# A change to a kernel

A Trainium2 kernel in raw Bass. Each change is traced through the code before it is run; then its result is given, and at the end why.

## The inputs

From the reference program:

~~~python
kernel_name = 'mk_seq_postln_d1_jaxref_r8_f2b1ae'
~~~

The reference program's inputs, by name, type and shape:

~~~text
L0_attn_hidden_states: float32 [2, 512, 512]
L0_attn_w_in: float32 [1284, 512]
L0_attn_conv_w: float32 [768, 4]
L0_attn_conv_b: float32 [768]
L0_attn_A_log: float32 [4]
L0_attn_D: float32 [4]
L0_attn_dt_bias: float32 [4]
L0_attn_w_out: float32 [512, 512]
L0_attn_ln1_w: float32 [512]
L0_attn_ln2_w: float32 [512]
L0_attn_gate_w: float32 [1792, 512]
L0_attn_up_w: float32 [1792, 512]
L0_attn_down_w: float32 [512, 1792]
L0_ffn_w_gate: float32 [1376, 512]
L0_ffn_w_up: float32 [1376, 512]
L0_ffn_w_down: float32 [512, 1376]
~~~

## The kernel

This version passes the check below. Parts that the changes do not touch are left out, as marked.

~~~python
from contextlib import ExitStack
import numpy as np
import concourse.bass as bass
from concourse import mybir
F32 = mybir.dt.float32
F32R = mybir.dt.float32r
BF16 = mybir.dt.bfloat16
FP8 = mybir.dt.float8e4
ALU = mybir.AluOpType
ACT = mybir.ActivationFunctionType
P = 128
NB, L, D = 2, 512, 512
KD = D // P
NC = L // P
NT = NB * NC
H = 4
NX = 2 + H
NZ = H
TAPS = 4
FM = 1792 // P
I = 1376
FF = -(-I // P)
NIN = (NX + NZ) // 2
EPS = 1e-5
RAW = 2 * KD * P
SCAN_ACT = 6
FILL = 8
NPRE = 11
def build_schedule():
    steps, loads = [], []
    def load(kind, *which):
        loads.append((kind, *which))
        return ("load", len(loads) - 1)
    def scan_parts(b):
        parts = []
        for r in range(NC + 2):
            state = [("state", b, r - 1)] if 1 <= r <= NC else []
            enter = [("chunk", b, r)] if r < NC else []
            norm = [("norm2", b, r - 2)] if r >= 2 else []
            decay = [("decay", b, r)] if r < NC else []
            if r + 1 < NC:
                decay.append(("until", b, r + 1))
            leave = [("outproj", b, r - 1)] if 1 <= r <= NC else []
            turn = [("turn2", b, r - 2)] if r >= 2 else []
            parts += [([], state + enter, norm), (decay, turn + leave, [])]
        return parts
    steps += [("norm1", t) for t in range(NC)]
    steps += [("turn1", 0), ("turn1", 1), ("prepare",), ("turn1", 2), ("turn1", 3), load("in", 0)]
    steps += [("norm1", 4), ("norm1", 5), ("dt", 0), load("in", 1), ("norm1", 6), ("norm1", 7)]
    steps.append(load("in", 2))
    parts = scan_parts(0)
    for j in range(NX + NZ):
        before, after, last = parts.pop(0) if j >= NX + NZ - 2 else ([], [], [])
        steps += before + [("inproj", 0, j)]
        if j in (0, 2):
            steps.append(load("in", 3 + j // 2))
        if j == 6:
            steps.append(("until", 0, 0))
        if 1 <= j <= NC:
            steps.append(("turn1", NC + j - 1))
        if 2 <= j < NX + 2:
            steps.append(("silu", 0, j - 2))
        if j in (5, 6):
            steps.append(load("out", j - 5))
        if j == NX + NZ - 2:
            steps.append(("dt", 1))
        if j == NX + NZ - 1:
            steps.append(("dtturn", 1))
        steps += after + [("conv", 0, j)] + last
        if j == 5:
            steps.append(("dtturn", 0))
    sums = [("sumgu", f) for f in range(FF)] + [("sumdn", p) for p in range(FF // 2 + 1)]
    later = scan_parts(1)
    for j in range(NX + NZ):
        before, after, last = parts.pop(0)
        if j >= NX + NZ - 2:
            early, middle, _ = later.pop(0)
            before, after = before + early, after + middle
        convolve = j < NX and j % 2 == 1
        steps += before + ([("conv", 1, j - 1)] if convolve else []) + [("inproj", 1, j)] + after
        steps += ([("conv", 1, j)] if convolve else []) + last
        if j in (2, 4, 6):
            steps += [("silu", 1, j - 2), ("silu", 1, j - 1)]
        if j in (0, 1, 2, 3, 5, 7):
            steps.append(load(*sums.pop(0)))
        if j >= NX + NZ - 2:
            steps.append(load("ga", j - (NX + NZ - 2)))
        if j == NX:
            steps.append(("until", 1, 0))
    assert not parts
    for s in range(NX + NZ):
        before, after, last = later.pop(0)
        first, second = [("p1", s)], [("p2", s - 1)] if s >= 1 else []
        turned = [c for kind, *_, c in after if kind == "turn2"]
        if s == NX + NZ - 1:
            steps += before + first + after + [("thigh", NC - 1), ("tlow", NC - 1)] + second + [("gsplit", 0)]
        elif s == SCAN_ACT:
            steps += before + second + after + first + last
        elif s == 0:
            steps += before + after + first + last
        elif turned and s < NX + NZ - 3:
            steps += before + first + [("turn2", 1, *turned), ("thigh", *turned)] + second
            steps += [step for step in after if step[0] != "turn2"] + [("tlow", *turned)] + last
        else:
            steps += before + first
            for step in after:
                steps.append(step)
                if step[0] == "turn2":
                    steps.append(("thigh", step[2]))
            steps += second + [("tlow", c) for c in turned] + last
        if s + 2 < NPRE:
            steps.append(load("ga", s + 2))
        if s in (0, 2, 4, 6):
            steps.append(load(*sums.pop(0)))
        if s == NX + NZ - 2:
            steps.append(load("gb", 0))
    steps += [("p1", NPRE - 1), ("p2", NPRE - 2), load("gb", 1), ("p2", NPRE - 1)]
    assert not later and NPRE == NX + NZ + 1
    tern = [("qgu", f) for f in range(FF)] + [("qdn", p) for p in range(FF // 2 + 1)]
    def ternary():
        which = tern.pop(0)
        halves = 1 if which == ("qdn", FF // 2) and FF % 2 else 2
        return [load(*which)], [("quant", which, i) for i in range(halves)]
    filler = {1: NPRE, 3: NPRE + 1, 5: NPRE + 2}
    halves = []
    for f in range(FM):
        steps.append(("p6", f))
        if f >= 1:
            steps += [("m1", f - 1), ("p4", f - 1)]
        if f + 1 < FM:
            steps.append(("gsplit", f + 1))
        if f + 2 < FM:
            steps.append(load("gb", f + 2))
        if f == FM - 1:
            steps.append(load("dn", 0))
        if f + 1 in filler:
            steps.append(load("ga", filler[f + 1]))
        steps.append(("p5", f))
        if f == FM - 1:
            steps += [("act", 0, 0), ("act", 0, 1)]
        if f in filler:
            steps.append(("p1", filler[f]))
        steps.append(("p7", f))
        if f < NPRE:
            steps.append(("silu0", f))
        steps.append(("p3", f))
        if f in filler:
            steps.append(("p2", filler[f]))
        if sums:
            steps.append(load(*sums.pop(0)))
        if f == 7:
            steps.append(("scales",))
        if f in (8, 10, 12):
            loads_now, halves = ternary()
            steps += loads_now
        if f >= 8:
            steps.append(halves.pop(0))
    steps += [("p4", FM - 1), load("dn", 1), ("m1", FM - 1)]
    for f in range(FM):
        if f % 2 == 0 and f // 2 + 2 < FM // 2:
            steps.append(load("dn", f // 2 + 2))
# ... lines 162 to 185 left out
    for b in range(NB):
        for f in range(FF):
# ... lines 188 to 193 left out
                steps.append(("qcvdn", dn_wide.pop(0)))
            if f >= 1:
                steps.append(("inter", b, f - 1))
            if tern and f in (2, 4):
                loads_now, halves = ternary()
                steps += loads_now
            if b == 0 and halves:
# ... lines 201 to 209 left out
SCHEDULE, LOADS = build_schedule()
RAW_SLOTS = 3
DN_EARLY = 9
GA_SLOTS = 3
A22_SLOTS = 3
ACT_SLOTS = 4
WARM_UP = 30
KEEP_WARM = {1: 11, 2: 8, 3: 9}
IN_ON_DVE = 2
INPROJ = [n for n, w in enumerate(LOADS) if w[0] == "in"]
SPLITS = [n for n, w in enumerate(LOADS) if w[0] == "out"]
PRODUCTS = [s for s in SCHEDULE if s[0] in ("p1", "p2", "p3", "p4", "p5", "p6", "p7")]
# ... lines 222 to 224 left out
        kind, at = s[0], s[1:]
# ... lines 226 to 231 left out
        elif kind in ("p6", "p3"):
# ... lines 233 to 239 left out
        elif kind in ("turn1", "ln1t", "scales", "dtturn"):
# ... lines 241 to 245 left out
        elif kind in ("outproj", "turn2", "ffndown"):
# ... lines 247 to 250 left out
JOBS_A, JOBS_B = psum_jobs()
JOB_A, JOB_B = {j: n for n, j in enumerate(JOBS_A)}, {j: n for n, j in enumerate(JOBS_B)}
BY_PRODUCTS = ("al", "p3", "p5", "p6", "p74")
DONE_A = [j for j in JOBS_A if j[0] not in BY_PRODUCTS]
DONE_B = [j for j in JOBS_B if j[0] not in BY_PRODUCTS]
def layer_kernel(nc, hidden, w_in, w_dt, conv_w, conv_b, a_log, d_skip, dt_bias, w_out, ln1_w, ln2_w,
                 w_gu, w_dn, f_gu, f_dn, out):
    with ExitStack() as ctx:
        def sb(name, shape, dt=F32, scope=ctx):
            return scope.enter_context(nc.sbuf_tensor(name, shape, dt))
        def sem(name):
            return ctx.enter_context(nc.semaphore(name))
        x = sb("x", [P, NT, D])
        xT_h = sb("xT_h", [P, KD, NB * L], F32R)
        xT_l = sb("xT_l", [P, KD, NB * L], F32R)
# ... lines 266 to 278 left out
        rstd = sb("rstd", [P, 4 * NT])
# ... lines 280 to 295 left out
        def overlay(*tiles):
            scope, end, made = ExitStack(), 0, []
            for name, offset, shape, dt in tiles:
                if offset > end:
                    sb(f"up_to_{name}", [P, (offset - end) // 4], F32, scope)
                made.append(sb(name, shape, dt, scope))
                end = offset + int(np.prod(shape[1:])) * {F32: 4, F32R: 4, BF16: 2, FP8: 1}[dt]
            scope.close()
            return made
# ... lines 305 to 317 left out
        xn, ln1_sb, wdt = overlay(("xn", 61440, [P, NT, D], F32), ("ln1_sb", 77824, [P, D], F32),
                                  ("wdt", 79872, [P, KD, P], F32R))
        tT_h, tT_l, alpha, act, beta, a22, wsum, u_t, v_t, c12, q8 = overlay(
            ("tT_h", 0, [P, 3, 2, L], F32R), ("tT_l", 12288, [P, 3, 2, L], F32R),
            ("alpha", 24576, [P, GA_SLOTS, 2, L], F32R), ("act", 36864, [P, FM, 2, L], F32),
            ("beta", 94208, [P, 2, 2, RAW], F32R), ("a22", 110592, [P, A22_SLOTS, 2, 2 * P], F32R),
            ("wsum", 116736, [P, 2, RAW], F32), ("u_t", 124928, [P, 2, L], F32), ("v_t", 129024, [P, L], F32),
            ("c12", 131072, [P, L], F32), ("q8", 133120, [P, FF, RAW], FP8))
# ... lines 326 to 333 left out
        psA = ctx.enter_context(nc.psum_tensor("psA", [P, 4, 512], F32))
        psB = ctx.enter_context(nc.psum_tensor("psB", [P, 4, 512], F32))
# ... lines 336 to 353 left out
        b_done = sem("b_done")
        a_free = [sem(f"a_free{i}") for i in range(4)]
        b_free = [sem(f"b_free{i}") for i in range(4)]
        sq_ready = sem("sq_ready")
        rstd_ready = sem("rstd_ready")
        nrm_ready = sem("nrm_ready")
        xTh_ready = sem("xTh_ready")
        aexp_ready = sem("aexp_ready")
        dte_in = sem("dte_in")
        dte_out = sem("dte_out")
# ... lines 364 to 407 left out
        dve_chain = sem("dve_chain")
        pool_chain = sem("pool_chain")
        def bank_a(job):
            return psA[:, JOB_A[job] % 4, :]
        def bank_b(job):
            return psB[:, JOB_B[job] % 4, :]
        def freed_a(job):
            return a_free[JOB_A[job] % 4], JOB_A[job] // 4 + 1
        def freed_b(job):
            return b_free[JOB_B[job] % 4], JOB_B[job] // 4 + 1
        def done_a(job):
            return a_done, DONE_A.index(job) + 1
        def done_b(job):
            return b_done, DONE_B.index(job) + 1
        def done_p(kind, f):
            return p_done, PRODUCTS.index((kind, f)) + 1
        def bank_of(job):
            return bank_a(job) if job in JOB_A else bank_b(job)
        def freed(job):
            return freed_a(job) if job in JOB_A else freed_b(job)
        def completed(job):
            return done_a(job) if job in JOB_A else done_b(job)
        def turned_b1(c):
            return bank_b(("turn2", 1, c)).rearrange("p (k q) -> p k q", k=KD)
        def heads(tile):
            return tile.rearrange("p (h q) -> p h q", h=H)
        def chunk(c):
            return slice(c * P, (c + 1) * P)
        def load_number(*load):
            return LOADS.index(load)
        def split_count(*load):
            return SPLITS.index(load_number(*load)) + 1
        def in_split(i):
            return (in_low_ready, i + 1) if i < IN_ON_DVE else (in_low_late, i + 1 - IN_ON_DVE)
        def dn_place(f):
            if f >= DN_EARLY:
                return dn_late, f - DN_EARLY
            return dn_early, (f + 6) % 8 if f < 8 else f
        def dn_tile(f):
            tile, slot = dn_place(f)
            return tile[:, slot, 0, :], tile[:, slot, 1, :]
        def dn_parts(p):
            (tile, slot), (other, _) = dn_place(2 * p), dn_place(2 * p + 1)
            if tile is other:
                return [(slice(0, RAW), tile[:, slot:slot + 2, 0, :], tile[:, slot:slot + 2, 1, :])]
            return [(slice(0, D), tile[:, slot:slot + 1, 0, :], tile[:, slot:slot + 1, 1, :]),
                    (slice(D, RAW), other[:, 0:1, 0, :], other[:, 0:1, 1, :])]
        def dn_place_free(p):
            if p == 0:
                return done_p("p2", FM - 1)
            if p == 1:
                return done_p("p5", FM - 1)
            return freed_a(("p74", FM - 1))
        def by_tile(columns):
            return columns.rearrange("p (t d) -> p t d", d=D)
        def raw_arrived(eng, n):
            eng.wait_ge(raw_loaded[n % RAW_SLOTS], 16 * (n // RAW_SLOTS + 1))
        def split_parts(n):
            kind, *at = LOADS[n]
            if kind == "in":
                return win_h[:, at[0], :], win_l[:, at[0], :]
            return wout_h[:, at[0], :], wout_l[:, at[0], :]
        def down_used(n):
            b, f = divmod(n, FM)
            if f == FM - 1:
                return completed(("down", b, NC - 1))
            return act_free, (FM - 1) * b + f + 1
        TERN = [n for n, w in enumerate(LOADS) if w[0] in ("qgu", "qdn")]
        SUMS = [n for n, w in enumerate(LOADS) if w[0] in ("sumgu", "sumdn")]
        TURNS = [s for s in SCHEDULE if s[0] in ("turn1", "ln1t") or s[:2] == ("turn2", 0)]
        NORMS = [s for s in SCHEDULE if s[0] in ("norm1", "outproj", "ln1", "ln2")]
        N_CONST = 16 * 6
        def norm_number(step):
            return NORMS.index(step)
        def tile_of(step):
            return step[1] if len(step) == 2 else NC * step[1] + step[2]
# ... lines 484 to 498 left out
        def sum_parts(n):
            return 2 if LOADS[n][0] == "sumgu" else down_width(LOADS[n][1]) // D
        def down_width(p):
            return RAW if 2 * p + 1 < FF else D
# ... lines 503 to 505 left out
            def load_x(t):
                sp.dma_start(x[:, t, :], hidden[t]).then_inc(x_loaded[t], 16)
# ... lines 508 to 536 left out
        def _(pool):
            chain = [0]
            def link(ins):
                chain[0] += 1
                ins.then_inc(pool_chain, 1)
                pool.wait_ge(pool_chain, chain[0])
            def reciprocal_deviation(step, mean_square, factor):
                i = norm_number(step)
                link(nc.gpsimd.tensor_scalar(var[:, i:i + 1], mean_square, factor, EPS, ALU.mult, ALU.add))
                nc.gpsimd.tensor_tensor(rstd[:, i:i + 1], var[:, i:i + 1], minus_half[:], ALU.pow)\
                    .then_inc(rstd_ready, 1)
# ... lines 548 to 561 left out
            def prepare():
                pool.wait_ge(consts_loaded, N_CONST)
                pool.wait_ge(wdt_ready, 2)
                nc.gpsimd.tensor_tensor(wdt[:, :, H:2 * H], wdt_raw[:], wdt[:, :, 0:H].bitcast(F32), ALU.subtract)\
                    .then_inc(wdt_ready, 1)
                nc.gpsimd.tensor_tensor(heads(diag_d[:]), ident[:].unsqueeze(1).to_broadcast([P, H, P]),
                                        dskip_sb[:].unsqueeze(2).to_broadcast([P, H, P]), ALU.mult)\
                    .then_inc(diag_ready, 1)
            def low_part_of_input(n):
                high, low = split_parts(n)
                pool.wait_ge(in_high_ready, INPROJ.index(n) + 1)
                raw_arrived(pool, n)
                nc.gpsimd.tensor_tensor(low, raw[:, n % RAW_SLOTS, :], high.bitcast(F32), ALU.subtract)\
                    .then_inc(in_low_late, 1)
            def weight_sums(n):
                f = LOADS[n][1]
                raw_arrived(pool, n)
                if f == 0:
                    pool.wait_ge(*done_b(("outproj", NB - 1, NC - 1)))
                a11, a12, a21, a22_raw = (raw[:, n % RAW_SLOTS, 2 * P * i:2 * P * (i + 1)] for i in range(4))
                s3, s4, s2, s1 = (wsum[:, f % 2, 2 * P * i:2 * P * (i + 1)] for i in range(4))
                link(nc.gpsimd.tensor_tensor(s1, a21, a22_raw, ALU.add))
                nc.gpsimd.tensor_tensor(s2, s1, a11, ALU.subtract).then_inc(wsum_ready, 1)
                nc.gpsimd.tensor_tensor(s3, a11, a21, ALU.subtract)
                pool.wait_ge(wsum_ready, 2 * f + 1)
                nc.gpsimd.tensor_tensor(s4, a12, s2, ALU.subtract).then_inc(wsum_ready, 1)
            def low_parts_of_sums(f):
                for i, cols in enumerate((slice(RAW // 2, RAW), slice(0, RAW // 2))):
                    pool.wait_ge(gb_high, 2 * f + i + 1)
                    nc.gpsimd.tensor_tensor(beta[:, f % 2, 1, cols], wsum[:, f % 2, cols],
                                            beta[:, f % 2, 0, cols].bitcast(F32), ALU.subtract).then_inc(gb_low, 1)
            def up_to_query(t):
                b, c = t // NC, t % NC
                pool.wait_ge(dt_ready, b + 1)
                if t >= 1:
                    last = ((t - 1) // NC, (t - 1) % NC)
                    pool.wait_ge(*done_b(("csb" if last[1] > 0 else "seg", *last)))
                for to, part in ((until_h, adt_h), (until_l, adt_l)):
                    nc.gpsimd.tensor_tensor(
                        heads(to[:]), tri[:].unsqueeze(1).to_broadcast([P, H, P]),
                        part[:, b, H * c:H * c + H].bitcast(F32).unsqueeze(2).to_broadcast([P, H, P]),
                        ALU.mult).then_inc(until_ready, 1)
                if t >= 1:
                    pool.wait_ge(dt_taken, t)
                nc.gpsimd.tensor_tensor(heads(dt_until[:]), tri[:].unsqueeze(1).to_broadcast([P, H, P]),
                                        dtT[:, b, H * c:H * c + H].unsqueeze(2).to_broadcast([P, H, P]), ALU.mult)\
                    .then_inc(dt_until_ready, 1)
            for step in SCHEDULE:
                kind, at = step[0], step[1:]
                if kind == "load" and LOADS[at[0]][0] == "out":
                    n = at[0]
                    high, low = split_parts(n)
                    pool.wait_ge(high_ready, SPLITS.index(n) + 1)
                    raw_arrived(pool, n)
                    nc.gpsimd.tensor_tensor(low, raw[:, n % RAW_SLOTS, :], high.bitcast(F32), ALU.subtract)\
# ... lines 617 to 621 left out
                elif kind == "norm1":
                    pool.wait_ge(sq_ready, at[0] + 1)
                    reciprocal_deviation(step, sq[:, at[0]:at[0] + 1], 1.0 / D)
                elif kind == "prepare":
                    prepare()
                elif kind == "load" and at[0] in INPROJ[IN_ON_DVE:]:
                    low_part_of_input(at[0])
                elif kind == "until":
                    up_to_query(tile_of(step))
                elif kind == "decay":
                    b, c = at
                    t = NC * b + c
                    if c < NC - 1:
                        i = (NC - 1) * b + c
                        pool.wait_ge(wend_ready, i + 1)
                        pool.wait_ge(*freed_b(("xb", b, c)))
                        if i >= 1:
                            before = (b, c - 1) if c else (b - 1, NC - 2)
                            pool.wait_ge(*done_b(("st", *before)))
                        nc.gpsimd.tensor_tensor(heads(xs[:]), xnbn[:, 0:P].unsqueeze(1).to_broadcast([P, H, P]),
                                                wend[:, t % 2, :].unsqueeze(2).to_broadcast([P, H, P]), ALU.mult)\
                            .then_inc(xs_ready, 1)
                    if c > 0:
                        i = (NC - 1) * b + c - 1
                        pool.wait_ge(*freed_b(("csb", b, c)))
                        pool.wait_ge(xbc_ready, NX * (b + 1))
                        nc.gpsimd.tensor_tensor(heads(ecs[:]), heads(ecs[:]), xbc[b][:, 2:NX, chunk(c)], ALU.mult)\
                            .then_inc(cs_scaled, 1)
                    pool.wait_ge(*freed_b(("cb", b, c)))
                    pool.wait_ge(diag_ready, 1)
                    nc.gpsimd.tensor_tensor(decay[:], decay[:], diag_d[:], ALU.add).then_inc(att_ready, 1)
                elif kind == "outproj":
                    t = tile_of(step)
                    i = NT + t
                    pool.wait_ge(sq_ready, i + 1)
                    reciprocal_deviation(step, sq[:, i:i + 1], 1.0 / D)
                    pool.wait_ge(*freed_b(step))
# ... lines 659 to 672 left out
        def _(s):
            def prepare():
                s.wait_ge(consts_loaded, N_CONST)
                s.wait_ge(wdt_ready, 1)
                nc.scalar.activation(wdt[:, :, 0:H], wdt_raw[:], ACT.Copy).then_inc(wdt_ready, 1)
                nc.scalar.activation(aneg[:], alog_sb[:], ACT.Exp).then_inc(aexp_ready, 1)
            sums = 0
            for step in SCHEDULE:
# ... lines 681 to 709 left out
                elif kind == "load" and LOADS[at[0]][0] == "ga":
# ... lines 711 to 715 left out
                    else:
                        s.wait_ge(*done_p("p2", f - GA_SLOTS))
                    nc.scalar.activation(alpha[:, f % GA_SLOTS, 0, :], raw[:, n % RAW_SLOTS, 0:KD * P], ACT.Copy)\
                        .then_inc(ga_high, 1)
                elif kind == "load" and LOADS[at[0]][0] == "gb":
# ... lines 721 to 723 left out
                    if f < A22_SLOTS:
                        s.wait_ge(*done_b(("outproj", NB - 1, NC - 1)))
                    else:
                        s.wait_ge(*done_p("p4", f - A22_SLOTS))
                    nc.scalar.activation(a22[:, f % A22_SLOTS, 0, :], raw[:, n % RAW_SLOTS, RAW - 2 * P:RAW], ACT.Copy)\
                        .then_inc(a22_high, 1)
# ... lines 730 to 741 left out
                        .then_inc(sq_ready, 1)
                elif kind == "prepare":
                    prepare()
                elif kind == "thigh":
                    c = at[0]
                    s.wait_ge(t_ready, 2 * c + 1)
                    nc.scalar.activation(tT_h[:, 0:2, :, chunk(c)], t_f[:, 0:2], ACT.Copy).then_inc(t_high, 1)
                    s.wait_ge(t_ready, 2 * c + 2)
                    nc.scalar.activation(xT_h[:, 0:2, chunk(NC + c)], t_f[:, 3], ACT.Copy)
                    nc.scalar.activation(xT_h[:, 2:4, chunk(NC + c)], turned_b1(c)[:, 2:4, :], ACT.Copy)
                    nc.scalar.activation(tT_h[:, 2, :, chunk(c)], t_f[:, 2], ACT.Copy).then_inc(t_high, 1)
                elif kind in ("turn1", "ln1t") or step[:2] == ("turn2", 0):
                    t = tile_of(step)
                    s.wait_ge(*done_b(step))
                    if kind == "turn2":
                        nc.scalar.activation(xT_f[:, :, chunk(t)], bank_b(step).rearrange("p (k q) -> p k q", k=KD),
                                             ACT.Copy)
                    nc.scalar.activation(xT_h[:, :, chunk(t)], bank_b(step).rearrange("p (k q) -> p k q", k=KD),
                                         ACT.Copy).then_inc(xTh_ready, 1)
                elif kind == "dt":
                    b = at[0]
                    s.wait_ge(*done_a(("dt", b)))
                    nc.scalar.activation(nrm[0:2 * H, b, :], bank_a(("dt", b))[0:2 * H, :], ACT.Copy)\
                        .then_inc(freed_a(("dt", b))[0], 1)
                elif kind == "dtturn":
                    b = at[0]
                    s.wait_ge(dte_in, b + 1)
                    nc.scalar.activation(dtw[:, 2, :], dtw[:, 1, :], ACT.Exp).then_inc(dte_out, 1)
                    s.wait_ge(dtl_in, b + 1)
                    nc.scalar.activation(dtw[:, 4, :], dtw[:, 3, :], ACT.Ln).then_inc(dtl_out, 1)
                elif kind == "inproj":
                    b, j = at
# ... lines 774 to 785 left out
                elif kind == "chunk":
                    b, c = at
                    t = NC * b + c
                    s.wait_ge(*done_b(("xb", b, c)))
                    if t >= 1:
                        s.wait_ge(*done_b(("y", (t - 1) // NC, (t - 1) % NC)))
                    nc.scalar.activation(xnbn[:], bank_b(("xb", b, c))[:, 0:2 * P], ACT.Copy)\
                        .then_inc(freed_b(("xb", b, c))[0], 1)
                    s.wait_ge(*done_b(("seg", b, c)))
                    nc.scalar.activation(decay[:], bank_b(("seg", b, c)), ACT.Exp)\
                        .then_inc(freed_b(("seg", b, c))[0], 1)
                    if c > 0:
                        job = ("csb", b, c)
                        s.wait_ge(*done_b(job))
                        nc.scalar.activation(gend[:, t % 2, :], heads(bank_b(job))[:, :, P - 1], ACT.Exp)\
                            .then_inc(gend_ready, 1)
# ... lines 802 to 856 left out
                elif kind == "ffn":
# ... lines 858 to 861 left out
                    if n >= 2:
                        s.wait_ge(*freed_a(("fu", (n - 2) // FF, (n - 2) % FF)))
                    nc.scalar.activation(gate_t[:, n % 2, :], bank_a(job), ACT.Copy).then_inc(freed_a(job)[0], 1)
                elif kind == "inter":
                    b, f = at
                    n = FF * b + f
                    s.wait_ge(*freed_a(("fu", b, f)))
                    nc.scalar.activation(int_h[:, f, :], prod_t[:, n % 2, :], ACT.Copy).then_inc(inth_ready, 1)
        @block.vector
        def _(v):
            chain = [0]
            def link(ins):
                chain[0] += 1
                ins.then_inc(dve_chain, 1)
                v.wait_ge(dve_chain, chain[0])
            def turned(step):
                n = TURNS.index(step)
                t = tile_of(step)
                v.wait_ge(xTh_ready, n + 1)
                nc.vector.tensor_tensor(xT_l[:, :, chunk(t)], bank_b(step).rearrange("p (k q) -> p k q", k=KD),
                                        xT_h[:, :, chunk(t)].bitcast(F32), ALU.subtract)\
                    .then_inc(freed_b(step)[0], 1)
            def statistics(t, i):
                link(nc.vector.bn_stats(bn6[:, i % 2, :], x[:, t, :]))
                nc.vector.bn_aggr(mv[:, i, :], bn6[:, i % 2, :]).then_inc(bn_ready, 1)
            for step in SCHEDULE:
                kind, at = step[0], step[1:]
                if kind == "norm1":
                    t = at[0]
                    v.wait_ge(rstd_ready, norm_number(step) + 1)
                    if t == 0:
                        v.wait_ge(ln1_loaded, 16)
                    v.wait_ge(x_loaded[t], 16)
                    nc.vector.scalar_tensor_tensor(out=xn[:, t, :], in0=x[:, t, :],
                                                   scalar=rstd[:, norm_number(step):norm_number(step) + 1],
                                                   in1=ln1_sb[:], op0=ALU.mult, op1=ALU.mult).then_inc(nrm_ready, 1)
                elif kind == "turn2" and at[0] == 1:
                    c = at[1]
                    b12, b22 = turned_b1(c)[:, 0:2, :], turned_b1(c)[:, 2:4, :]
                    v.wait_ge(*done_b(step))
                    link(nc.vector.tensor_tensor(t_f[:, 0], b12, xT_f[:, 0:2, chunk(c)], ALU.subtract))
                    nc.vector.tensor_tensor(t_f[:, 1], b22, t_f[:, 0], ALU.subtract).then_inc(t_ready, 1)
                    v.wait_ge(t_ready, 2 * c + 1)
                    nc.vector.tensor_tensor(t_f[:, 3], t_f[:, 1], xT_f[:, 0:2, chunk(c)], ALU.subtract)
                    nc.vector.tensor_tensor(t_f[:, 2], xT_f[:, 2:4, chunk(c)], t_f[:, 1], ALU.subtract)\
                        .then_inc(t_ready, 1)
                elif kind == "tlow":
                    c = at[0]
                    v.wait_ge(t_high, 2 * c + 1)
                    nc.vector.tensor_tensor(tT_l[:, 0:2, :, chunk(c)], t_f[:, 0:2],
                                            tT_h[:, 0:2, :, chunk(c)].bitcast(F32), ALU.subtract).then_inc(t_low, 1)
                    v.wait_ge(t_high, 2 * c + 2)
                    nc.vector.tensor_tensor(xT_l[:, 0:2, chunk(NC + c)], t_f[:, 3],
                                            xT_h[:, 0:2, chunk(NC + c)].bitcast(F32), ALU.subtract)
                    job = ("turn2", 1, c)
                    nc.vector.tensor_tensor(xT_l[:, 2:4, chunk(NC + c)], turned_b1(c)[:, 2:4, :],
                                            xT_h[:, 2:4, chunk(NC + c)].bitcast(F32), ALU.subtract)\
                        .then_inc(freed_b(job)[0], 1)
                    nc.vector.tensor_tensor(tT_l[:, 2, :, chunk(c)], t_f[:, 2],
                                            tT_h[:, 2, :, chunk(c)].bitcast(F32), ALU.subtract).then_inc(t_low, 1)
                elif kind == "load" and LOADS[at[0]][0] == "ga":
                    n = at[0]
# ... lines 924 to 946 left out
                elif kind == "dtturn":
                    b = at[0]
                    v.wait_ge(*done_b(step))
                    v.wait_ge(aexp_ready, 1)
                    by_chunk = "p (c h) -> p c h"
# ... lines 952 to 958 left out
                    v.wait_ge(*freed_b(step))
                    nc.vector.scalar_tensor_tensor(out=dtw[:, 1, :], in0=dtw[:, 0, :], scalar=-1.0, in1=dtw[:, 0, :],
                                                   op0=ALU.mult, op1=ALU.min).then_inc(dte_in, 1)
                    v.wait_ge(dte_out, b + 1)
                    nc.vector.tensor_scalar(dtw[:, 3, :], dtw[:, 2, :], 1.0, None, ALU.add).then_inc(dtl_in, 1)
                    v.wait_ge(dtl_in, b + 1)
                    link(nc.vector.scalar_tensor_tensor(out=dtw[:, 5, :], in0=dtw[:, 3, :], scalar=-1.0,
                                                        in1=dtw[:, 2, :], op0=ALU.add, op1=ALU.subtract))
                    link(nc.vector.tensor_scalar(dtw[:, 6, :], dtw[:, 3, :], -0.5, 1.5, ALU.mult, ALU.add))
                    link(nc.vector.tensor_tensor(dtw[:, 5, :], dtw[:, 5, :], dtw[:, 6, :], ALU.mult))
                    v.wait_ge(dtl_out, b + 1)
                    link(nc.vector.tensor_tensor(dtw[:, 7, :], dtw[:, 4, :], dtw[:, 5, :], ALU.subtract))
                    link(nc.vector.scalar_tensor_tensor(out=dtT[:, b, :], in0=dtw[:, 0, :], scalar=0.0,
                                                        in1=dtw[:, 7, :], op0=ALU.max, op1=ALU.add))
# ... lines 973 to 991 left out
                elif kind == "decay":
# ... lines 993 to 995 left out
                    v.wait_ge(dt_until_ready, t + 1)
                    nc.vector.tensor_tensor(decay[:], decay[:], dt_until[:], ALU.mult).then_inc(dt_taken, 1)
                    v.wait_ge(dt_taken, t + 1)
                    if c < NC - 1:
# ... lines 1000 to 1062 left out
                    nc.vector.tensor_tensor(v_t[:], bank_b(("p5", f)), u_t[:, f % 2, :], ALU.add).then_inc(v_ready, 1)
# ... lines 1064 to 1067 left out
                    nc.vector.tensor_tensor(bank_b(("p5", f)), bank_a(("p74", f)), v_t[:], ALU.add)\
# ... lines 1069 to 1078 left out
                    nc.vector.tensor_tensor(act[:, f, 1, :], bank_b(("p5", f)), c12[:], ALU.mult)\
# ... lines 1080 to 1179 left out
        def _(pe):
            def open_a(job):
                if JOB_A[job] >= 4:
                    pe.wait_ge(a_free[JOB_A[job] % 4], JOB_A[job] // 4)
                return bank_a(job)
            def open_b(job):
                if JOB_B[job] >= 4:
                    pe.wait_ge(b_free[JOB_B[job] % 4], JOB_B[job] // 4)
                return bank_b(job)
            def split_product(ps, parts, low_weights):
                for i, (sh, _, mh, ml) in enumerate(parts):
                    nc.tensor.matmul(ps, sh, mh, start=i == 0, stop=False)
                    nc.tensor.matmul(ps, sh, ml, start=False, stop=False)
                if low_weights:
                    pe.wait_ge(*low_weights)
                for i, (_, sl, mh, _) in enumerate(parts):
                    done = nc.tensor.matmul(ps, sl, mh, start=False, stop=i == len(parts) - 1)
                return done
            def product(ps, weights, moving, opens, low_weights):
# ... lines 1199 to 1208 left out
                nc.tensor.matmul(ps, weights[:, 1, chunk(1)], high[:, 1, :], start=False, stop=True,
                                 skip_group_check=not opens).then_inc(p_done, 1)
            def moving_x(b, k):
                return xT_h[:, k:k + 2, b * L:(b + 1) * L], xT_l[:, k:k + 2, b * L:(b + 1) * L]
            def moving_t(i):
                return tT_h[:, i], tT_l[:, i]
            def sum_weights(f, i):
                return beta[:, f % 2, :, 2 * P * i:2 * P * (i + 1)]
            def turn(step, tile):
                ps = open_b(step)
                for k in range(KD):
                    done = nc.tensor.transpose(ps[:, chunk(k)], tile[:, chunk(k)], ident[:])
                done.then_inc(b_done, 1)
            def seq(tile, k, b):
                return tile[:, k, b * L:(b + 1) * L]
            pe.wait_ge(consts_ready, 1)
            def keep_warm(n):
                for _ in range(n):
                    nc.tensor.transpose(psA[:, 3, 0:P], ident[:], ident[:])
            keep_warm(WARM_UP)
            for step in SCHEDULE:
                kind, at = step[0], step[1:]
                if kind == "turn1":
                    pe.wait_ge(nrm_ready, at[0] + 1)
                    turn(step, xn[:, at[0], :])
                    keep_warm(KEEP_WARM.get(at[0], 0))
                elif kind == "turn2":
                    t = tile_of(step)
                    pe.wait_ge(nrm_ready, NT + t + 1)
                    turn(step, nrm2)
                elif kind == "ln1t":
                    pe.wait_ge(ln1_ready, at[0] + 1)
                    turn(step, x[:, at[0], :])
                elif kind == "dt":
                    b = at[0]
                    pe.wait_ge(xTh_ready, TURNS.index(("turn1", NC * b + NC - 1)) + 1)
                    pe.wait_ge(wdt_ready, 3)
                    ps = open_a(("dt", b))
                    for k in range(KD):
                        nc.tensor.matmul(ps, wdt[:, k, :], seq(xT_h, k, b), start=k == 0, stop=False)
                    for c in range(NC):
                        pe.wait_ge(*freed_b(("turn1", NC * b + c)))
                    for k in range(KD):
                        done = nc.tensor.matmul(ps, wdt[:, k, :], seq(xT_l, k, b), start=False, stop=k == KD - 1)
                    done.then_inc(a_done, 1)
                elif kind == "dtturn":
                    b = at[0]
                    pe.wait_ge(*freed_a(("dt", b)))
                    ps = open_b(step)
                    for c in range(NC):
# ... lines 1259 to 1261 left out
                elif kind == "inproj":
                    b, j = at
                    for c in range(NC if j == 0 else 0):
                        pe.wait_ge(*freed_b(("turn1", NC * b + c)))
                    pe.wait_ge(in_high_ready, j // 2 + 1)
                    ps = open_a(("in", b, j))
# ... lines 1268 to 1396 left out
def _columns(w, per):
    n_out, n_in = w.shape
    a = w.reshape(n_out // (per * P), per * P, n_in // P, P)
    return np.ascontiguousarray(a.transpose(0, 3, 2, 1)).reshape(n_out // (per * P), P, -1)
def _gate_up(gate, up):
    return np.ascontiguousarray(np.concatenate([_columns(gate, 1), _columns(up, 1)], axis=2))
def _down(w):
    n_out, n_in = w.shape
    a = w.T.reshape(n_in // (2 * P), 2, P, n_out)
    return np.ascontiguousarray(a.transpose(0, 2, 1, 3)).reshape(n_in // (2 * P), P, 2 * n_out)
def kernel(**inputs):
# ... lines 1408 to 1413 left out
    def padded(w, axis, tiles):
        pad = [(0, 0), (0, 0)]
        pad[axis] = (0, tiles * P - w.shape[axis])
        return np.pad(w, pad)
# ... lines 1418 to 1436 left out
    args = [nc.dram_tensor(f"in_{k}", v.shape, mybir.dt.from_np(v.dtype), kind="ExternalInput").ap()
            for k, v in arrays.items()]
    out = nc.dram_tensor("out", (NT, P, D), F32, kind="ExternalOutput").ap()
# ... lines 1440 to 1443 left out
~~~

## The check

Each version is built for the chip and then run in the instruction-level simulator with its race detector on. The run must end, and the outputs must be finite and agree with the reference within bounds. A version can fail by a data race, a semaphore race, a deadlock, NaN or inf, wrong values, a read of memory that it has not written, or a refusal by the build. The simulator fills memory that was never written with NaN and refuses most reads of bytes that still belong to an earlier tile.

## Change 1, to the kernel above

~~~diff
--- before.py
+++ after.py
@@ -46,18 +46,25 @@
         return parts
     steps += [("norm1", t) for t in range(NC)]
     steps += [("turn1", 0), ("turn1", 1), ("prepare",), ("turn1", 2), ("turn1", 3), load("in", 0)]
-    steps += [("norm1", 4), ("norm1", 5), ("dt", 0), load("in", 1), ("norm1", 6), ("norm1", 7)]
-    steps.append(load("in", 2))
+    steps += [("dt", 0), load("in", 1), load("in", 2)]
     parts = scan_parts(0)
     for j in range(NX + NZ):
         before, after, last = parts.pop(0) if j >= NX + NZ - 2 else ([], [], [])
         steps += before + [("inproj", 0, j)]
+        if j < 3:
+            steps.append((("dtturn", "dtlog", "dtend")[j], 0))
+        if j == 0:
+            steps += [("norm1", 4), ("norm1", 5)]
+        if j == 1:
+            steps += [("norm1", 6), ("norm1", 7)]
         if j in (0, 2):
             steps.append(load("in", 3 + j // 2))
-        if j == 6:
+        if 1 <= j <= NC:
+            steps.append(("scale1", NC + j - 1))
+        if j == 5:
             steps.append(("until", 0, 0))
-        if 1 <= j <= NC:
-            steps.append(("turn1", NC + j - 1))
+        if 3 <= j < NC + 3:
+            steps.append(("turn1", NC + j - 3))
         if 2 <= j < NX + 2:
             steps.append(("silu", 0, j - 2))
         if j in (5, 6):
@@ -65,10 +72,8 @@
         if j == NX + NZ - 2:
             steps.append(("dt", 1))
         if j == NX + NZ - 1:
-            steps.append(("dtturn", 1))
+            steps += [("dtturn", 1), ("dtlog", 1)]
         steps += after + [("conv", 0, j)] + last
-        if j == 5:
-            steps.append(("dtturn", 0))
     sums = [("sumgu", f) for f in range(FF)] + [("sumdn", p) for p in range(FF // 2 + 1)]
     later = scan_parts(1)
     for j in range(NX + NZ):
@@ -78,43 +83,48 @@
             before, after = before + early, after + middle
         convolve = j < NX and j % 2 == 1
         steps += before + ([("conv", 1, j - 1)] if convolve else []) + [("inproj", 1, j)] + after
+        if j == 0:
+            steps.append(("dtend", 1))
         steps += ([("conv", 1, j)] if convolve else []) + last
         if j in (2, 4, 6):
             steps += [("silu", 1, j - 2), ("silu", 1, j - 1)]
         if j in (0, 1, 2, 3, 5, 7):
             steps.append(load(*sums.pop(0)))
-        if j >= NX + NZ - 2:
-            steps.append(load("ga", j - (NX + NZ - 2)))
+        if j == NX + NZ - 1:
+            steps += [load("ga", 0), load("ga", 1)]
         if j == NX:
             steps.append(("until", 1, 0))
     assert not parts
+    later_work = []
     for s in range(NX + NZ):
         before, after, last = later.pop(0)
         first, second = [("p1", s)], [("p2", s - 1)] if s >= 1 else []
+        alpha = [load("ga", s + 2)] if s + 2 < NPRE else []
+        if s in (0, 2, 4, 6):
+            alpha.append(load(*sums.pop(0)))
         turned = [c for kind, *_, c in after if kind == "turn2"]
         if s == NX + NZ - 1:
-            steps += before + first + after + [("thigh", NC - 1), ("tlow", NC - 1)] + second + [("gsplit", 0)]
-        elif s == SCAN_ACT:
-            steps += before + second + after + first + last
-        elif s == 0:
-            steps += before + after + first + last
-        elif turned and s < NX + NZ - 3:
-            steps += before + first + [("turn2", 1, *turned), ("thigh", *turned)] + second
-            steps += [step for step in after if step[0] != "turn2"] + [("tlow", *turned)] + last
+            steps += before + first + after + [("thigh", NC - 1), ("tbank", NC - 1), ("tlow", NC - 1)] + second
+            assert not later_work
+        elif s % 2 == 0:
+            if s == 0:
+                steps += after + later_work + first
+            elif s == SCAN_ACT:
+                steps += second + after + later_work + first
+            else:
+                steps += first + after + later_work + second
+            steps += last + alpha
+            later_work = []
         else:
+            assert not before or before[0][0] == "decay"
             steps += before + first
-            for step in after:
-                steps.append(step)
-                if step[0] == "turn2":
-                    steps.append(("thigh", step[2]))
-            steps += second + [("tlow", c) for c in turned] + last
-        if s + 2 < NPRE:
-            steps.append(load("ga", s + 2))
-        if s in (0, 2, 4, 6):
-            steps.append(load(*sums.pop(0)))
+            for c in turned:
+                steps += [("turn2", 1, c), ("thigh", c), ("tbank", c)]
+            steps += second + [step for step in after if step[0] != "turn2"] + last
+            later_work = [("tlow", c) for c in turned] + alpha
         if s == NX + NZ - 2:
             steps.append(load("gb", 0))
-    steps += [("p1", NPRE - 1), ("p2", NPRE - 2), load("gb", 1), ("p2", NPRE - 1)]
+    steps += [("p1", NPRE - 1), ("gsplit", 0), ("p2", NPRE - 2), load("gb", 1), ("p2", NPRE - 1)]
     assert not later and NPRE == NX + NZ + 1
     tern = [("qgu", f) for f in range(FF)] + [("qdn", p) for p in range(FF // 2 + 1)]
     def ternary():
@@ -129,33 +139,35 @@
             steps += [("m1", f - 1), ("p4", f - 1)]
         if f + 1 < FM:
             steps.append(("gsplit", f + 1))
+        steps.append(("p5", f))
         if f + 2 < FM:
             steps.append(load("gb", f + 2))
-        if f == FM - 1:
-            steps.append(load("dn", 0))
-        if f + 1 in filler:
-            steps.append(load("ga", filler[f + 1]))
-        steps.append(("p5", f))
-        if f == FM - 1:
-            steps += [("act", 0, 0), ("act", 0, 1)]
         if f in filler:
             steps.append(("p1", filler[f]))
         steps.append(("p7", f))
         if f < NPRE:
             steps.append(("silu0", f))
+        if f == FM - 1:
+            steps.append(("act", 0, 0))
         steps.append(("p3", f))
+        if f == FM - 2:
+            steps.append(load("dn", 0))
+        if f == FM - 1:
+            steps.append(("act", 0, 1))
+        if f + 1 in filler:
+            steps.append(load("ga", filler[f + 1]))
         if f in filler:
             steps.append(("p2", filler[f]))
         if sums:
             steps.append(load(*sums.pop(0)))
         if f == 7:
             steps.append(("scales",))
-        if f in (8, 10, 12):
+        if f in (8, 10):
             loads_now, halves = ternary()
             steps += loads_now
-        if f >= 8:
+        if 8 <= f < 12:
             steps.append(halves.pop(0))
-    steps += [("p4", FM - 1), load("dn", 1), ("m1", FM - 1)]
+    steps += [("m1", FM - 1), ("p4", FM - 1), load("dn", 1)]
     for f in range(FM):
         if f % 2 == 0 and f // 2 + 2 < FM // 2:
             steps.append(load("dn", f // 2 + 2))
@@ -194,7 +206,7 @@
                 steps.append(("qcvdn", dn_wide.pop(0)))
             if f >= 1:
                 steps.append(("inter", b, f - 1))
-            if tern and f in (2, 4):
+            if tern and f in (0, 2, 4):
                 loads_now, halves = ternary()
                 steps += loads_now
             if b == 0 and halves:
@@ -357,6 +369,9 @@
         sq_ready = sem("sq_ready")
         rstd_ready = sem("rstd_ready")
         nrm_ready = sem("nrm_ready")
+        scaled = sem("scaled")
+        scaled_nrm = sem("scaled_nrm")
+        t_bank = sem("t_bank")
         xTh_ready = sem("xTh_ready")
         aexp_ready = sem("aexp_ready")
         dte_in = sem("dte_in")
@@ -622,6 +637,10 @@
                 elif kind == "norm1":
                     pool.wait_ge(sq_ready, at[0] + 1)
                     reciprocal_deviation(step, sq[:, at[0]:at[0] + 1], 1.0 / D)
+                elif kind == "scale1":
+                    t = at[0]
+                    pool.wait_ge(scaled, t - NC + 1)
+                    nc.gpsimd.tensor_tensor(xn[:, t, :], xn[:, t, :], ln1_sb[:], ALU.mult).then_inc(scaled_nrm, 1)
                 elif kind == "prepare":
                     prepare()
                 elif kind == "load" and at[0] in INPROJ[IN_ON_DVE:]:
@@ -742,13 +761,20 @@
                         .then_inc(sq_ready, 1)
                 elif kind == "prepare":
                     prepare()
+                elif kind == "scale1":
+                    t = at[0]
+                    i = norm_number(("norm1", t))
+                    s.wait_ge(rstd_ready, i + 1)
+                    nc.scalar.activation(xn[:, t, :], x[:, t, :], ACT.Copy, scale=rstd[:, i:i + 1]).then_inc(scaled, 1)
                 elif kind == "thigh":
                     c = at[0]
+                    s.wait_ge(*done_b(("turn2", 1, c)))
+                    nc.scalar.activation(xT_h[:, 2:4, chunk(NC + c)], turned_b1(c)[:, 2:4, :], ACT.Copy)\
+                        .then_inc(t_bank, 1)
                     s.wait_ge(t_ready, 2 * c + 1)
                     nc.scalar.activation(tT_h[:, 0:2, :, chunk(c)], t_f[:, 0:2], ACT.Copy).then_inc(t_high, 1)
                     s.wait_ge(t_ready, 2 * c + 2)
                     nc.scalar.activation(xT_h[:, 0:2, chunk(NC + c)], t_f[:, 3], ACT.Copy)
-                    nc.scalar.activation(xT_h[:, 2:4, chunk(NC + c)], turned_b1(c)[:, 2:4, :], ACT.Copy)
                     nc.scalar.activation(tT_h[:, 2, :, chunk(c)], t_f[:, 2], ACT.Copy).then_inc(t_high, 1)
                 elif kind in ("turn1", "ln1t") or step[:2] == ("turn2", 0):
                     t = tile_of(step)
@@ -767,6 +793,8 @@
                     b = at[0]
                     s.wait_ge(dte_in, b + 1)
                     nc.scalar.activation(dtw[:, 2, :], dtw[:, 1, :], ACT.Exp).then_inc(dte_out, 1)
+                elif kind == "dtlog":
+                    b = at[0]
                     s.wait_ge(dtl_in, b + 1)
                     nc.scalar.activation(dtw[:, 4, :], dtw[:, 3, :], ACT.Ln).then_inc(dtl_out, 1)
                 elif kind == "inproj":
@@ -888,6 +916,8 @@
                 kind, at = step[0], step[1:]
                 if kind == "norm1":
                     t = at[0]
+                    if t >= NC:
+                        continue
                     v.wait_ge(rstd_ready, norm_number(step) + 1)
                     if t == 0:
                         v.wait_ge(ln1_loaded, 16)
@@ -905,6 +935,13 @@
                     nc.vector.tensor_tensor(t_f[:, 3], t_f[:, 1], xT_f[:, 0:2, chunk(c)], ALU.subtract)
                     nc.vector.tensor_tensor(t_f[:, 2], xT_f[:, 2:4, chunk(c)], t_f[:, 1], ALU.subtract)\
                         .then_inc(t_ready, 1)
+                elif kind == "tbank":
+                    c = at[0]
+                    job = ("turn2", 1, c)
+                    v.wait_ge(t_bank, c + 1)
+                    nc.vector.tensor_tensor(xT_l[:, 2:4, chunk(NC + c)], turned_b1(c)[:, 2:4, :],
+                                            xT_h[:, 2:4, chunk(NC + c)].bitcast(F32), ALU.subtract)\
+                        .then_inc(freed_b(job)[0], 1)
                 elif kind == "tlow":
                     c = at[0]
                     v.wait_ge(t_high, 2 * c + 1)
@@ -913,10 +950,6 @@
                     v.wait_ge(t_high, 2 * c + 2)
                     nc.vector.tensor_tensor(xT_l[:, 0:2, chunk(NC + c)], t_f[:, 3],
                                             xT_h[:, 0:2, chunk(NC + c)].bitcast(F32), ALU.subtract)
-                    job = ("turn2", 1, c)
-                    nc.vector.tensor_tensor(xT_l[:, 2:4, chunk(NC + c)], turned_b1(c)[:, 2:4, :],
-                                            xT_h[:, 2:4, chunk(NC + c)].bitcast(F32), ALU.subtract)\
-                        .then_inc(freed_b(job)[0], 1)
                     nc.vector.tensor_tensor(tT_l[:, 2, :, chunk(c)], t_f[:, 2],
                                             tT_h[:, 2, :, chunk(c)].bitcast(F32), ALU.subtract).then_inc(t_low, 1)
                 elif kind == "load" and LOADS[at[0]][0] == "ga":
@@ -959,6 +992,8 @@
                     v.wait_ge(*freed_b(step))
                     nc.vector.scalar_tensor_tensor(out=dtw[:, 1, :], in0=dtw[:, 0, :], scalar=-1.0, in1=dtw[:, 0, :],
                                                    op0=ALU.mult, op1=ALU.min).then_inc(dte_in, 1)
+                elif kind == "dtlog":
+                    b = at[0]
                     v.wait_ge(dte_out, b + 1)
                     nc.vector.tensor_scalar(dtw[:, 3, :], dtw[:, 2, :], 1.0, None, ALU.add).then_inc(dtl_in, 1)
                     v.wait_ge(dtl_in, b + 1)
@@ -966,6 +1001,10 @@
                                                         in1=dtw[:, 2, :], op0=ALU.add, op1=ALU.subtract))
                     link(nc.vector.tensor_scalar(dtw[:, 6, :], dtw[:, 3, :], -0.5, 1.5, ALU.mult, ALU.add))
                     link(nc.vector.tensor_tensor(dtw[:, 5, :], dtw[:, 5, :], dtw[:, 6, :], ALU.mult))
+                elif kind == "dtend":
+                    b = at[0]
+                    by_chunk = "p (c h) -> p c h"
+                    chunks_heads = [P, NC, H]
                     v.wait_ge(dtl_out, b + 1)
                     link(nc.vector.tensor_tensor(dtw[:, 7, :], dtw[:, 4, :], dtw[:, 5, :], ALU.subtract))
                     link(nc.vector.scalar_tensor_tensor(out=dtT[:, b, :], in0=dtw[:, 0, :], scalar=0.0,
@@ -1229,12 +1268,15 @@
             for step in SCHEDULE:
                 kind, at = step[0], step[1:]
                 if kind == "turn1":
-                    pe.wait_ge(nrm_ready, at[0] + 1)
+                    if at[0] < NC:
+                        pe.wait_ge(nrm_ready, at[0] + 1)
+                    else:
+                        pe.wait_ge(scaled_nrm, at[0] - NC + 1)
                     turn(step, xn[:, at[0], :])
                     keep_warm(KEEP_WARM.get(at[0], 0))
                 elif kind == "turn2":
                     t = tile_of(step)
-                    pe.wait_ge(nrm_ready, NT + t + 1)
+                    pe.wait_ge(nrm_ready, NC + t + 1)
                     turn(step, nrm2)
                 elif kind == "ln1t":
                     pe.wait_ge(ln1_ready, at[0] + 1)
~~~

### Trace

1. Hunks in order.
 - Batch 0 in-projection loop: `dt` moves ahead of loads in1/in2. `dtturn` is split into `dtturn`, `dtlog`, `dtend` at j=0,1,2. norm1 4..7 move to j=0,1. New `scale1` 4..7 at j=1..4. `turn1` 4..7 at j=3..6. `until` at j=5.
 - Batch 1 loop: `dtend` 1 at j=0; ga 0 and ga 1 both at j=9.
 - s-loop: rewritten; new `tbank`; `tlow` and the odd ga loads are deferred to the next even s; gsplit 0 moves later.
 - FM loop: gb, dn 0, ga and act steps are reordered; one ternary load moves to the later FFN loop.
 - Semaphores `scaled`, `scaled_nrm`, `t_bank` are added.
 - Pool and ACT: `scale1` on xn. ACT `thigh`: the bank read moves to the front.
 - DVE: norm1 skips t>=4; `tbank` takes the bank read from `tlow`; dt is split.
 - PE: new waits for turn1 and turn2.

2. Count of `nrm_ready`. DVE now increments it for norm1 0..3 only, because of `if t >= NC: continue`. turn2 waits `NC + t + 1`: the first (t=0) needs 5, the last (t=7) needs 12. Four plus eight turn2 norms gives 12, so the printed counts agree.

3. `scale1` chain. ACT waits `rstd_ready, i + 1` with i=4 for t=4 and i=7 for t=7, because norm1 steps keep their order in NORMS. ACT writes xn[:, 4] and raises `scaled` to 1. Pool waits `t - NC + 1` = 1, multiplies in place and raises `scaled_nrm` to 1. PE waits `at[0] - NC + 1` = 1. At t=7 all three waits are 4. Program order has scale1 at j=1..4 and turn1 at j=3..6, so no cycle. The scale pointer and both Pool operands are in SBUF, so they are legal.

4. Does Pool read `ln1_sb` before its DMA lands? Pool has no `ln1_loaded` wait. ACT's turn1 0 waits done_b, PE's turn waited `nrm_ready` 1, and DVE's norm1 0 waited `ln1_loaded`. ACT turn1 0 precedes ACT scale1 4, whose `scaled` gates Pool. The path is closed by `pool.wait_ge(scaled, t - NC + 1)`. The xn bytes now live until turn1 7 at j=6; other early overlays (lines 305 to 317) are left out and are not judged.

5. dt split. DVE `dtturn` raises dte_in; ACT does Exp and raises dte_out; DVE `dtlog` waits it and raises dtl_in; ACT `dtlog` does Ln and raises dtl_out; DVE `dtend` waits it. For b=0 these sit at j=0,1,2; for b=1 at j=9 and then j=0 of the next loop. Can b=1 overwrite a dtw row still being read? Row 1 is rewritten after DVE waited dte_out 1, row 3 after dtl_out 1, and row 2 by ACT after dte_in 2, which follows DVE's b=0 work. `until` 0 at j=5 comes after dtend at j=2, and its `dt_ready` wait remains. `chunks_heads` and `by_chunk` are set again in `dtend`.

6. s-loop contents. Even branches leave out `before`. scan_parts alternates `[]` and `decay`; the first two parts go to the previous loop, so s=0 takes the first part of r=1, whose `before` is empty, and so does every even s. Odd branches add it. Turned chunks are c=0,1,2 at s=3,5,7, with `tlow` at s=4,6,8; c=3 is wholly in s=9. At s=8 later_work is emptied, so the assert at s=9 holds.

7. ga 3 (from s=1) is emitted in s=2 and waits p2 0, issued at s=1. ga 4 ends s=2 and waits p2 1, issued earlier in s=2. ga 9 is in s=8, ga 10 later in s=8 waiting p2 7, issued before it in s=8. p1 3 at s=3 finds ga 3 already scheduled. No cycle shows.

8. t_f reuse. turn2 1 at s=5 rewrites t_f on DVE. tlow 0 at s=4 had waited `t_high` 2, so ACT's reads are over. The xT_l[:, 2:4] write now occurs in tbank, before tlow's final `t_low` increment on DVE.

9. The bank of turn2(1,c). Before, ACT's read of `turned_b1(c)[:, 2:4, :]` stood after `s.wait_ge(t_ready, 2 * c + 2)`, and therefore after both DVE reads of that bank. Now ACT does `s.wait_ge(*done_b(("turn2", 1, c)))` and immediately reads `turned_b1(c)[:, 2:4, :]`. DVE, at the same step, does `v.wait_ge(*done_b(step))` and reads `b12` (columns 0:2) and then `b22` (columns 2:4) of the same 2 KiB bank on all 128 partitions. Does anything order the two? `t_ready` is waited by ACT only after its read; `t_bank` is waited by DVE only in `tbank`, after its own two reads. For c=0 at s=3 both engines are released by one increment, and so again for c=1,2,3.

10. Is a pair of reads harmful? The Trainium skill's PSUM page states that ScalarE and VectorE accessing one bank and quadrant at once collide, reads against reads included, disjoint columns too, and that the readers mostly get wrong data. The values in the bank do not change, so an ordinary read/write check would not object; only a bank-conflict check would. Every printed pairing of ACT and DVE on a turned bank elsewhere is serialised, for example `v.wait_ge(xTh_ready, n + 1)` in `turned`.

11. FM loop. dn 0 at f=12 waits p2 13, issued at f=5 by `filler`, so no deadlock. gb f+2 after p5 still follows gsplit. Ternary pairs go from three to two there, and the later loop gains f=0, keeping the total if the unseen loops are as before. Parts of act, qcvdn and psum_jobs are left out and are not judged. `m1` before `p4` at the end matches the order inside the loop.

12. Weighing. Semaphore counts and schedule order hold in the printed lines. The one removed ordering is ACT's bank read against DVE's two reads in turn2(1,c), which is unordered on every schedule and would be met first at c=0. The forecast is a PSUM bank conflict reported as a race; the doubt is whether the check counts two reads as one.

Verdict before the run: it fails with a data race (chance of passing: 45 in 100).

### Result

The version failed with a data race.

~~~text
PsumBankConflict: PSUM bank conflict (core 0): DVE READ(psB) and the earlier Activation READ(psB) both use PSUM bank 4, partitions 0-31, and nothing orders them: the earlier instruction is Activation instruction #138 and engine DVE is only synchronized with Activation instructions through #134.
Prior Instruction I-1050 : ACT Activation wait:S[b_done]>=57 out=[dt.float32r@xT_h_set+2560:[[4096, 128], [1024, 2], [1, 128]]] in=[dt.float32@psB_set+256:[[2048, 128], [1, 256]], 0, 1, 0] func=ActivationFunctionType.Copy  update:S[t_bank]++1
Current Instruction I-1974 : DVE TensorTensor wait:S[b_done]>=57 out=[dt.float32@t_f_set:[[1024, 128], [1, 256]]] in=[dt.float32@psB_set:[[2048, 128], [1, 256]], dt.float32@xT_f_set:[[2048, 128], [512, 2], [1, 128]]] op=AluOpType.subtract  update:S[dve_chain]++1
~~~

## Trying a fix

Step 9 found it. Offset 2560 in `xT_h_set` is c=0. Activation #138 raises `t_bank`; DVE's `b12` read raises `dve_chain`; both wait only `b_done` 57. ACT's bank read has to follow DVE's `t_ready` increment 2c+1, which comes after both DVE reads.

~~~diff
--- before.py
+++ after.py
@@ -769,8 +769,7 @@
                 elif kind == "thigh":
                     c = at[0]
-                    s.wait_ge(*done_b(("turn2", 1, c)))
+                    s.wait_ge(t_ready, 2 * c + 1)
                     nc.scalar.activation(xT_h[:, 2:4, chunk(NC + c)], turned_b1(c)[:, 2:4, :], ACT.Copy)\
                         .then_inc(t_bank, 1)
-                    s.wait_ge(t_ready, 2 * c + 1)
                     nc.scalar.activation(tT_h[:, 0:2, :, chunk(c)], t_f[:, 0:2], ACT.Copy).then_inc(t_high, 1)
                     s.wait_ge(t_ready, 2 * c + 2)
~~~

The `t_ready` increment 2c+1 belongs to DVE's `b22` read, and `link` has already waited out the `b12` read, so ACT enters the bank after both. DVE returns only in `tbank`, behind `t_bank`. No count changes, and DVE reaches that increment without `t_bank`, so no cycle arises. The early bank release stays. The remaining risk is a second fault in the reordered FM loop or left-out lines. Chance of passing: 77 in 100.

The patched version passed the check.

The run confirms that the order from `t_ready` clears the conflict and that no second fault stops the check; the patched version was not run on a chip. The patch cures the fault: it gives up only the overlap of ACT's bank copy with DVE's two bank reads, and keeps `tbank` and its early release of the bank. That ACT's read "has to follow" the DVE reads is stricter than the rule: any wait that keeps the accesses apart, in either order, removes the conflict. The run does not prove the change's other hunks singly.

## Why change 1 failed

The rule comes from the message and the Trainium skill's PSUM page: ScalarE and VectorE accesses to one bank and quadrant collide, reads against reads and disjoint columns included, and colliding readers mostly get wrong data. Before the change, `s.wait_ge(t_ready, 2 * c + 2)` stood in front of ACT's copy and kept it behind both DVE reads. A chip would be harmed if the two overlap (not run).

The trace in hindsight. The forecast was right. Step 9 decided it, and step 10 supplied the read-against-read rule; the result settles the doubt left in step 12 whether the check counts two reads. Step 1 was false on one point: `("dt", 0)` already stood before loads in1 and in2 in the first kernel, and what it moved ahead of is norm1 4 and 5. Step 3 was false on one number: at t=7 ACT waits for `rstd_ready` 8, since the wait is `i + 1` with i=7; the waits on `scaled` and `scaled_nrm` are 4. Step 7 was false on one small point: ga 4 does not end s=2, since a sum load is appended after it; its wait for p2 1 still holds. The forecast rested on none of these. Step 4's remark that Pool has no `ln1_loaded` wait rests partly on left-out Pool lines, though the path through `scaled` closes it anyway. Step 11's ternary total and its statement that dn 0 waits for p2 13 rest on left-out lines (`dn_place_free` is printed, its use is not), the first marked as conditional. The passing run found no fault in either.

To carry over. When a change moves an access to a PSUM bank by TensorE, ScalarE or VectorE ahead of a wait, check whether that wait also kept it apart from another of these engines' accesses to the same bank and quadrant, reads included, even at disjoint columns.
